# A change to a kernel

A Trainium2 kernel in raw Bass. Each change is traced through the code before it is run; then its result is given, and at the end why.

## The inputs

From the reference program:

~~~python
kernel_name = 'mk_cond_resid_d4_seqx_r4_8ca259'
~~~

The reference program's inputs, by name, type and shape:

~~~text
x: float32 [64, 64, 512]
itok_B_0_3: int32 [64]
itok_B_0_6: int32 [64]
itok_B_0_7: int32 [64]
itok_B_1_198: int32 [64]
L0_cond_W_base: float32 [512, 512]
L0_cond_Wt: float32 [512, 512]
L0_cond_A: float32 [4, 16, 512]
L0_cond_B_w: float32 [4, 512, 16]
L0_cond_Wp: float32 [512, 512]
L0_cond_scaling: float32 [4]
L1_cond_W: float32 [512, 512]
L1_cond_A: float32 [8, 16, 512]
L1_cond_Bm: float32 [8, 512, 16]
L1_cond_scalings: float32 [8]
L2_cond_weights: float32 [8, 64, 64]
L3_cond_weights: float32 [200, 64, 64]
~~~

## The kernel

This version passes the check below. Parts that the changes do not touch are left out, as marked.

~~~python
from contextlib import ExitStack
import concourse.bass as bass
from concourse import mybir
ALU = mybir.AluOpType
ACT = mybir.ActivationFunctionType
F32 = mybir.dt.float32
F32R = mybir.dt.float32r
I32 = mybir.dt.int32
PART = 128
BATCH = 64
SEQ = 64
D = 512
RANK = 16
E0 = 4
E1 = 8
E2 = 8
E3 = 200
KC = D // PART
PAIRS = BATCH * SEQ // PART
QUAD = 4
QUADS = PAIRS // QUAD
EARLY_W3 = 25
# ... lines 23 to 25 left out
ZR = 4 * RANK
def p_slot(i):
    return QUAD * (i & 1)
def wait(eng, sem, value):
    if not isinstance(value, int) or value > 0:
        eng.wait_ge(sem, value)
def build(nc, x, e0_ids, e1_ids, e2_ids, e3_ids, w_base, w_t, a0, b0, w_p, s0, w1, a1, b1, s1, w2, w3, out):
    ctx = ExitStack()
    with ctx:
        def sb(name, shape, dt=F32, of=ctx):
            return of.enter_context(nc.sbuf_tensor(name, shape, dt))
        def sem(name):
            return ctx.enter_context(nc.semaphore(name))
        v_table = nc.dram_tensor("v_table", [T0_ROWS + R1, 2 * D], F32, kind="Internal").ap()
        ident = sb("ident", [PART, PART])
        ident2 = sb("ident2", [PART, SEQ])
# ... lines 42 to 48 left out
        w3_rows = sb("w3_rows", [PART, PAIRS], I32)
        first = ExitStack()
        w1_sb = sb("w1_sb", [PART, KC, D], of=first)
        wp_sb = sb("wp_sb", [PART, KC, D], of=first)
        first.close()
        g01 = sb("g01", [PART, 2, KC, D], F32R)
        second = ExitStack()
        wb_sb = sb("wb_sb", [PART, KC, D], of=second)
        wt_sb = sb("wt_sb", [PART, KC, D], of=second)
        second.close()
        xh = [sb(f"xh{n}", [PART, D], F32R) for n in range(2)]
        xl = [sb(f"xl{n}", [PART, D], F32R) for n in range(2)]
        y_rest = [sb(f"y_rest{n}", [PART, D]) for n in range(2)]
        u_sel = [sb(f"u_sel{n}", [PART, KC, 2, ZR], F32R) for n in range(2)]
        third = ExitStack()
        wpT = sb("wpT", [PART, 2, KC, D], F32R, of=third)
        third.close()
        t0_parts = sb("t0_parts", [PART, E1 // 2, 2, D], F32R, of=third)
        third.close()
        o_sb = sb("o_sb", [PART, QUAD, D])
        yy = [sb(f"yy{n}", [PART, KC, 2, PART], F32R) for n in range(2)]
# ... lines 70 to 94 left out
        u_tab = sb("u_tab", [PART, 2, KC, E0 + E1, RANK], F32R)
        w2T = sb("w2T", [PART, E2, SEQ])
        w3_all = sb("w3_all", [PART, PAIRS, SEQ])
        p_mix = sb("p_mix", [PART, 2 * QUAD, 2, PART], F32R)
        w2_diag = [sb(f"w2_diag{u}", [PART, PART]) for u in range(QUAD)]
        x_raw = sb("x_raw", [PART, QUAD, D])
        z = [sb(f"z{n}", [PART, PART], F32R) for n in range(2)]
        z_part = sb("z_part", [PART, 2, PART])
        v_sel = [sb(f"v_sel{u}", [PART, 2, D], F32R) for u in range(QUAD)]
        y_ps = [ctx.enter_context(nc.psum_tensor(f"y_ps{n}", [PART, 2 * D], F32)) for n in range(2)]
        o_ps = [ctx.enter_context(nc.psum_tensor(f"o_ps{n}", [PART, D], F32)) for n in range(2)]
        z_ps = ctx.enter_context(nc.psum_tensor("z_ps", [PART, D], F32))
        p_ps = ctx.enter_context(nc.psum_tensor("p_ps", [PART, D], F32))
        bank = [y_ps[0][:, 0:D], y_ps[0][:, D:], y_ps[1][:, 0:D], y_ps[1][:, D:],
                o_ps[0][:, :], o_ps[1][:, :], z_ps[:, :], p_ps[:, :]]
        ones_set = sem("ones_set")
        ident_set = sem("ident_set")
        ident2_set = sem("ident2_set")
        zero_set = sem("zero_set")
        ids_in, e3_in = sem("ids_in"), sem("e3_in")
        a1_in, w1_in, wb_in = sem("a1_in"), sem("w1_in"), sem("wb_in")
# ... lines 116 to 122 left out
        setup_ps = sem("setup_ps")
        setup_act = sem("setup_act")
        setup_dve = sem("setup_dve")
        table_out = sem("table_out")
        iota_set, code_step, code_set, rows_set = sem("iota_set"), sem("code_step"), sem("code_set"), sem("rows_set")
        w2_placed = sem("w2_placed")
        p_done, ph_set, pl_set = sem("p_done"), sem("ph_set"), sem("pl_set")
        x_in = [sem(f"x_in{h}") for h in range(2)]
        xh_set, xl_set = sem("xh_set"), sem("xl_set")
        y_done, yh_set, yl_set = sem("y_done"), sem("yh_set"), sem("yl_set")
        rest_set = sem("rest_set")
        z_rest, z_rest2 = sem("z_rest"), sem("z_rest2")
        u_placed = sem("u_placed")
        z_done, zh_set, zl_set = sem("z_done"), sem("zh_set"), sem("zl_set")
        v_in = [sem(f"v_in{u}") for u in range(QUAD)]
        v_twice = sem("v_twice")
# ... lines 139 to 143 left out
        ORDER = {"wpT_0": 0, "wpT_1": 1, "wpT_2": 2, "wpT_3": 3, "v0": 4, "a1T": 1, "g1_0": 5, "v0T": 2,
# ... lines 145 to 147 left out
        ACT_STEPS = ["wpT_0", "b0_high", "wpT_1", "wpT_2", "wpT_3", "v0", "a1T", "g1_0", "v0T", "g1_1",
# ... lines 149 to 151 left out
        DVE_STEPS = ["wpT_0", "wpT_1", "wpT_2", "wpT_3", "b0_low", "a1T", "v0T", "g1_0", "g1_1",
# ... lines 153 to 155 left out
        ACT_DONE = {name: n + 1 for n, name in enumerate(ACT_STEPS)}
        DVE_DONE = {name: n + 1 for n, name in enumerate(DVE_STEPS)}
        place = {name: n for n, name in enumerate(ORDER)}
        def bank_of(name):
            return bank[ORDER[name]]
        block = ctx.enter_context(nc.Block())
        @block.sync
        def _(sp):
# ... lines 164 to 172 left out
            sp.dma_start(a1_sb[:, :], a1.rearrange("f r d -> (f r) d")).then_inc(a1_in, 16)
            sp.dma_start(wb_sb[:, :, :], w_base.rearrange("(c p) d -> p c d", p=PART)).then_inc(wb_in, 16)
            sp.dma_start(b1_sb[:, :, :, :], b1.rearrange("e (p s) r -> p e s r", s=KC)).then_inc(b1_in, 16)
            sp.dma_start(s1_sb[:, :], s1.partition_broadcast(PART)).then_inc(b1_in, 16)
            sp.dma_start(a0_sb[:, :], a0.rearrange("e r d -> (e r) d")).then_inc(a0_in, 16)
            sp.dma_start(w2_sb[:, :, :], w2.rearrange("(n g) c d -> (g c) n d", g=2)).then_inc(w2_in, 16)
            sp.dma_start(wt_sb[:, :, :], w_t.rearrange("(c p) d -> p c d", p=PART)).then_inc(wt_in, 16)
            def load(i, h):
                wait(sp, xl_set, QUAD * (i - 1) + 2 * h + 2)
                sp.dma_start(x_raw[:, 2 * h:2 * h + 2, :],
                             x_rows[:, bass.ds(QUAD * i + 2 * h, 2), :]).then_inc(x_in[h], 16)
            def store_last(u):
                sp.wait_ge(o_set, QUAD * (QUADS - 1) + u + 1)
                sp.dma_start(out_rows[:, PAIRS - QUAD + u, :], o_sb[:, u, :]).then_inc(o_out[u // 2], 16)
            def store(i, h):
                sp.wait_ge(o_set, QUAD * i + 2 * h + 2)
                sp.dma_start(out_rows[:, bass.ds(QUAD * i + 2 * h, 2), :],
                             o_sb[:, 2 * h:2 * h + 2, :]).then_inc(o_out[h], 16)
            for h in range(2):
                load(0, h)
            def fetch_v(i, u):
                wait(sp, o_done, QUAD * (i - 1) + u + 1)
                code = sp.value_load(ef_code[0:1, bass.ds(QUAD * i + u, 1)], min_val=0, max_val=(E0 * E1) ** 2 - 1)
                for b in range(2):
                    ef = (code >> (5 * b)) & (E0 * E1 - 1)
                    f = (code >> (5 * b + 2)) & (E1 - 1)
                    for part, row in ((0, ef * RANK), (1, f * RANK + T0_ROWS)):
                        to = 32 * b + 16 * part
                        sp.dma_start(v_sel[u][to:to + RANK, :, :].rearrange("p h d -> p (h d)").bitcast(F32),
                                     v_table[bass.ds(row, RANK), :]).then_inc(v_in[u], 16)
            sp.wait_ge(setup_dve, DVE_DONE["v1_low"])
            sp.dma_start(v_table[T0_ROWS:, :],
# ... lines 205 to 207 left out
                sp.dma_start(v_table[PART * n:PART * n + PART, :],
                             t0_parts[:, n, :, :].rearrange("p h d -> p (h d)").bitcast(F32)).then_inc(table_out, 16)
            sp.wait_ge(table_out, 16 * (1 + E1 // 2))
            sp.wait_ge(zero_set, 7 + QUAD)
            sp.wait_ge(code_set, 1)
            for u in range(QUAD):
                fetch_v(0, u)
            def turn(i):
                for h in range(2):
                    load(i + 1, h)
                    store(i, h)
                    for u in range(2 * h, 2 * h + 2):
                        fetch_v(i + 1, u)
# ... lines 221 to 228 left out
        def _(pool):
            nc.gpsimd.memset(ident[:, :], 0.0).then_inc(ones_set, 1)
            nc.gpsimd.iota(lane[:, :], pattern=[[0, PAIRS]], base=0, channel_multiplier=1).then_inc(iota_set, 1)
            nc.gpsimd.memset(owner[:, :], 1.0).then_inc(ones_set, 1)
            pool.wait_ge(ones_set, 2)
            nc.gpsimd.affine_select(out=ident[:, :], in_=ident[:, :], compare_op=ALU.not_equal, fill=1.0,
                                    base=0, pattern=[[-1, PART]], channel_multiplier=1).then_inc(ident_set, 1)
            nc.gpsimd.affine_select(out=owner[:, :], in_=owner[:, :], compare_op=ALU.is_ge, fill=0.0,
                                    base=0, pattern=[[-RANK, E1]], channel_multiplier=1).then_inc(ones_set, 1)
            pool.wait_ge(ones_set, 3)
            nc.gpsimd.affine_select(out=owner[:, :], in_=owner[:, :], compare_op=ALU.is_ge, fill=0.0,
                                    base=RANK - 1, pattern=[[RANK, E1]], channel_multiplier=-1).then_inc(ident_set, 1)
            for t in w2_diag:
                nc.gpsimd.memset(t[:, :], 0.0).then_inc(zero_set, 1)
            for t in z:
                nc.gpsimd.memset(t[:, :].bitcast(F32), 0.0).then_inc(zero_set, 1)
            nc.gpsimd.memset(p_mix[:, :, :, :].bitcast(F32), 0.0).then_inc(zero_set, 1)
            def gather_w3(pairs):
                for j in pairs:
                    pool.indirect_dma_start(
                        out=w3_all[:, j, :], out_offset=None, in_=w3_flat,
                        in_offset=bass.IndirectOffsetOnAxis(ap=w3_rows[:, j:j + 1], axis=0)
                    ).then_inc(w3_in[min(j // QUAD, 2)], 16)
            def place_u(i, u):
                code = pool.value_load(ef_code[0:1, bass.ds(QUAD * i + u, 1)], min_val=0, max_val=(E0 * E1) ** 2 - 1)
                for b in range(2):
                    for part, e in ((0, (code >> (5 * b)) & (E0 - 1)), (1, ((code >> (5 * b + 2)) & (E1 - 1)) + E0)):
                        col = 32 * b + 16 * part
                        nc.gpsimd.tensor_copy(
                            u_sel[u % 2][:, :, :, col:col + RANK],
                            u_tab[:, :, :, bass.ds(e, 1), :].rearrange("p h k a r -> p k h (a r)")
                        ).then_inc(u_placed, 1)
# ... lines 261 to 263 left out
            for k in range(KC):
                blk = wb_sb[:, k, PART * k:PART * k + PART]
                nc.gpsimd.tensor_tensor(blk, blk, ident[:, :], ALU.add).then_inc(wb_plus, 1)
            for t in v_sel:
                nc.gpsimd.memset(t[:, 1, :].bitcast(F32), 0.0).then_inc(zero_set, 1)
            gather_w3(range(QUAD, EARLY_W3))
            pool.wait_ge(code_set, 1)
# ... lines 271 to 273 left out
            gather_w3(range(EARLY_W3, PAIRS))
            def turn(i, last=False):
                for u in range(QUAD):
                    if not (last and u >= 2):
                        pool.wait_ge(z_done, QUAD * i + u + 1)
                        place_u(i + (u + 2) // QUAD, (u + 2) % QUAD)
# ... lines 280 to 284 left out
        def _(act):
            def read(name, dst, src):
                act.wait_ge(setup_ps, place[name] + 1)
                nc.scalar.activation(dst, src, ACT.Copy).then_inc(setup_act, 1)
            def read_table(name, first_e, heads, src):
                read(name, u_tab[:, 0, :, first_e:first_e + heads, :].rearrange("p k e r -> p k (e r)"),
                     src.rearrange("p (k r) -> p k r", k=KC))
            def high(dst, src):
                nc.scalar.activation(dst, src, ACT.Copy).then_inc(setup_act, 1)
            for s in range(KC):
                read(f"wpT_{s}", wpT[:, 0, s, :], bank_of(f"wpT_{s}"))
                if s == 0:
                    act.wait_ge(b_scaled, 1)
                    high(b0_by[:, 0, :, :, :], b0_now[:, :, :, :])
            read("v0", v0[:, :], bank_of("v0")[0:R0, :])
            read("a1T", a1T[:, 0, :, :].rearrange("p k r -> p (k r)"), bank_of("a1T"))
            for k in range(KC):
                read(f"g1_{k}", g1[:, 0, k, :], bank_of(f"g1_{k}"))
                if k == 0:
                    read("v0T", v0T[:, 0, :, :, :], bank_of("v0T")[:, 0:KC * R0].rearrange("p (k r) -> p k r", k=KC)
                         .unsqueeze(2).to_broadcast([PART, KC, 2, R0]))
            act.wait_ge(wb_plus, KC)
            for h in range(2):
                high(wb[:, 0, 2 * h:2 * h + 2, :], wb_sb[:, 2 * h:2 * h + 2, :])
            read("a0T", a0T[:, 0, :, :].rearrange("p k r -> p (k r)"), bank_of("a0T")[:, 0:KC * R0])
            act.wait_ge(setup_dve, DVE_DONE["cross"])
            high(cross[:, 0, :, :], cross_all[:, :, :])
            read("v1", v1[:, :].rearrange("p (n s) -> p s n", s=KC),
                 bank_of("v1").rearrange("p (s n) -> p s n", s=KC))
            act.wait_ge(setup_act, ACT_DONE["v1"])
            high(v1_parts[:, 0, :], v1[:, :])
            act.wait_ge(wt_in, 16)
            high(wt[:, 0, :, :], wt_sb[:, :, :])
            read("v0g1", v0g1[:, :], bank_of("v0g1"))
            read("gu1T", gu1T[:, :], bank_of("gu1T"))
            read("g01_0", g01[:, 0, 0, :], bank_of("g01_0"))
            for n in range(E1 // 2):
                act.wait_ge(setup_dve, DVE_DONE[f"t0_{n}"])
                high(t0_parts[:, n, 0, :], t0_sum[:, n % 2, :])
            read_table("gu1", E0, E1, bank_of("gu1"))
            read("u0T", u0T[:, :], bank_of("u0T")[0:R0, :])
            read("g01_1", g01[:, 0, 1, :], bank_of("g01_1"))
            read_table("u0", 0, E0, bank_of("u0")[:, 0:KC * R0])
            read("g01_2", g01[:, 0, 2, :], bank_of("g01_2"))
            def split_x(i, u):
                i, u = i + u // QUAD, u % QUAD
                act.wait_ge(x_in[u // 2], 16 * (i + 1))
                wait(act, y_done, QUAD * i + u - 1)
                nc.scalar.activation(xh[u % 2][:, :], x_raw[:, u, :], ACT.Copy).then_inc(xh_set, 1)
            def high_y(i, u):
                i, u = i + u // QUAD, u % QUAD
                act.wait_ge(y_done, QUAD * i + u + 1)
                wait(act, o_done, QUAD * i + u - 1)
                nc.scalar.activation(yy[u % 2][:, :, 0, :],
                                     y_ps[u % 2][:, :].rearrange("p (k h t) -> p h k t", k=KC, h=2)[:, 0],
                                     ACT.Copy).then_inc(yh_set, 1)
            def high_p(i):
                act.wait_ge(p_done, i + 1)
                wait(act, y_done, QUAD * (i - 1))
                for b in range(2):
                    rows = slice(SEQ * b, SEQ * b + SEQ)
                    nc.scalar.activation(p_mix[rows, bass.ds(p_slot(i), QUAD), 0, rows],
                                         p_ps[rows, 0:QUAD * SEQ].rearrange("p (n d) -> p n d", d=SEQ),
                                         ACT.Copy).then_inc(ph_set, 1)
            def double_v(i, u):
                i, u = i + u // QUAD, u % QUAD
                act.wait_ge(v_in[u], 64 * (i + 1))
                wait(act, o_done, QUAD * (i - 1) + u + 1)
                nc.scalar.activation(v_sel[u][ZR:, 0, :], v_sel[u][0:ZR, 0, :].bitcast(F32),
                                     ACT.Copy).then_inc(v_twice, 1)
            def copy_out(i, u):
                act.wait_ge(o_done, QUAD * i + u + 1)
                wait(act, o_out[u // 2], 16 * i)
                nc.scalar.activation(o_sb[:, u, :], o_ps[u % 2][:, :], ACT.Copy).then_inc(o_set, 1)
            def step(i, u, last):
                high_y_due = not (last and u == QUAD - 1)
                if high_y_due:
                    high_y(i, u + 1)
                act.wait_ge(z_done, QUAD * i + u + 1)
                wait(act, o_done, QUAD * i + u - 1)
                for b in range(2):
                    rows, toks = slice(ZR // 2 * b, ZR // 2 * b + ZR // 2), slice(SEQ * b, SEQ * b + SEQ)
                    nc.scalar.activation(z[u % 2][rows, toks], z_ps[rows, toks], ACT.Copy).then_inc(zh_set, 1)
                if not (last and u >= QUAD - 2):
                    split_x(i, u + 2)
                if u == 1 and not last:
                    high_p(i + 1)
                if high_y_due:
                    double_v(i, u + 1)
                copy_out(i, u)
            act.wait_ge(zero_set, 7 + QUAD)
            act.wait_ge(setup_dve, DVE_DONE["wt_low"])
            high_p(0)
            split_x(0, 0)
            split_x(0, 1)
            read("g01_3", g01[:, 0, 3, :], bank_of("g01_3"))
            act.wait_ge(table_out, 16 * (1 + E1 // 2))
            high_y(0, 0)
            double_v(0, 0)
            for u in range(QUAD):
                step(0, u, False)
            with act.Fori(1, QUADS - 1) as i:
                for u in range(QUAD):
# ... lines 388 to 391 left out
        def _(dve):
            def link(ins):
                steps[0] += 1
                ins.then_inc(code_step, 1)
                dve.wait_ge(code_step, steps[0])
# ... lines 397 to 408 left out
            def scale(n, b_in, b_sb, b_by, s_sb):
                dve.wait_ge(b_in, 32)
                nc.vector.tensor_tensor(b_by[:, :, :, :].rearrange("p s e r -> p e s r"), b_sb[:, :, :, :],
                                        s_sb[:, :].unsqueeze(2).unsqueeze(3).to_broadcast([PART, n, KC, RANK]),
                                        ALU.mult).then_inc(b_scaled, 1)
            def read(name, dst, src, in1, op):
                dve.wait_ge(setup_ps, place[name] + 1)
                nc.vector.tensor_tensor(dst, src, in1, op).then_inc(setup_dve, 1)
            def low(dst, src, high, ready):
                dve.wait_ge(setup_act, ACT_DONE[ready])
                nc.vector.tensor_tensor(dst, src, high.bitcast(F32), ALU.subtract).then_inc(setup_dve, 1)
            def read_low(name, dst, src, high):
                dve.wait_ge(setup_act, ACT_DONE[name])
                read(name, dst, src, high.bitcast(F32), ALU.subtract)
            def read_low_table(name, first_e, heads, src):
                now = u_tab[:, :, :, first_e:first_e + heads, :].rearrange("p h k e r -> p h k (e r)")
                read_low(name, now[:, 1], src.rearrange("p (k r) -> p k r", k=KC), now[:, 0])
# ... lines 426 to 431 left out
            for k in range(KC):
                blk = w1_sb[:, k, PART * k:PART * k + PART]
                nc.vector.tensor_tensor(blk, blk, ident[:, :], ALU.add).then_inc(w1_plus, 1)
            for b in range(2):
                half = slice(SEQ * b, SEQ * b + SEQ)
                nc.vector.tensor_copy(ident2[half, :], ident[half, half]).then_inc(ident2_set, 1)
            read_low("a1T", a1T[:, 1, :, :].rearrange("p k r -> p (k r)"), bank_of("a1T"),
                     a1T[:, 0, :, :].rearrange("p k r -> p (k r)"))
# ... lines 440 to 474 left out
            for n in range(E1 // 2):
                if n >= 2:
                    dve.wait_ge(setup_dve, DVE_DONE[f"t0_{n - 2}_low"])
                read(f"t0_{n}", t0_sum[:, n % 2, :], bank_of(f"t0_{n}"), v0g1[:, :], ALU.add)
                if n > 0:
                    low(t0_parts[:, n - 1, 1, :], t0_sum[:, (n - 1) % 2, :], t0_parts[:, n - 1, 0, :],
                        f"t0_{n - 1}_high")
            low(t0_parts[:, n, 1, :], t0_sum[:, n % 2, :], t0_parts[:, n, 0, :], f"t0_{n}_high")
            def split_x(i, u):
                i, u = i + u // QUAD, u % QUAD
                dve.wait_ge(xh_set, QUAD * i + u + 1)
                wait(dve, y_done, QUAD * i + u - 1)
                nc.vector.tensor_tensor(xl[u % 2][:, :], x_raw[:, u, :], xh[u % 2][:, :].bitcast(F32),
                                        ALU.subtract).then_inc(xl_set, 1)
            def low_y(i, u):
                i, u = i + u // QUAD, u % QUAD
                dve.wait_ge(yh_set, QUAD * i + u + 1)
                wait(dve, o_done, QUAD * i + u - 1)
                y = y_ps[u % 2][:, :].rearrange("p (k h t) -> p h k t", k=KC, h=2)
                rest = y_rest[u % 2][:, :].rearrange("p (k t) -> p k t", k=KC)
                nc.vector.tensor_tensor(rest, y[:, 0], yy[u % 2][:, :, 0, :].bitcast(F32),
                                        ALU.subtract).then_inc(rest_set, 1)
                dve.wait_ge(rest_set, QUAD * i + u + 1)
                nc.vector.tensor_tensor(yy[u % 2][:, :, 1, :], y[:, 1], rest, ALU.add).then_inc(yl_set, 1)
            def low_z(i, u):
                half = ZR // 2
                for b in range(2):
                    rows, toks = slice(half * b, half * b + half), slice(SEQ * b, SEQ * b + SEQ)
                    nc.vector.tensor_tensor(z_part[ZR + half * b:ZR + half * (b + 1), 0, toks], z_ps[rows, toks],
                                            z[u % 2][rows, toks].bitcast(F32), ALU.subtract).then_inc(z_rest, 1)
                for b in range(2):
                    rows, small = slice(half * b, half * b + half), slice(ZR + half * b, ZR + half * b + half)
                    toks = slice(SEQ * b, SEQ * b + SEQ)
                    dve.wait_ge(z_rest, 2 * (QUAD * i + u) + b + 1)
                    nc.vector.tensor_tensor(z_part[small, 1, toks], z_ps[small, toks], z_part[small, 0, toks],
                                            ALU.add).then_inc(z_rest2, 1)
                for b in range(2):
                    rows, small = slice(half * b, half * b + half), slice(ZR + half * b, ZR + half * b + half)
                    toks = slice(SEQ * b, SEQ * b + SEQ)
                    dve.wait_ge(z_rest2, 2 * (QUAD * i + u) + b + 1)
                    nc.vector.tensor_tensor(z[u % 2][small, toks], z_ps[rows, PART + SEQ * b:PART + SEQ * b + SEQ],
                                            z_part[small, 1, toks], ALU.add).then_inc(zl_set, 1)
            def low_p(i):
                dve.wait_ge(ph_set, 2 * (i + 1))
                wait(dve, y_done, QUAD * (i - 1))
                for b in range(2):
                    rows = slice(SEQ * b, SEQ * b + SEQ)
                    now = p_mix[rows, bass.ds(p_slot(i), QUAD), :, rows].rearrange("p n h d -> p h n d")
                    nc.vector.tensor_tensor(now[:, 1],
                                            p_ps[rows, 0:QUAD * SEQ].rearrange("p (n d) -> p n d", d=SEQ),
                                            now[:, 0].bitcast(F32), ALU.subtract).then_inc(pl_set, 1)
            def add_w3(i):
                if isinstance(i, int) and i < 2:
                    dve.wait_ge(w3_in[i], 16 * QUAD)
                else:
                    dve.wait_ge(w3_in[2], 16 * (PAIRS - 2 * QUAD))
                w = w3_all[:, bass.ds(QUAD * i, QUAD), :]
                nc.vector.tensor_tensor(w, w, ident2[:, :].unsqueeze(1).to_broadcast([PART, QUAD, SEQ]),
                                        ALU.add).then_inc(w3_plus, 1)
            def load_g(i):
                return dve.value_load(g_code[0:1, bass.ds(i, 1)], min_val=0, max_val=E2 ** (2 * QUAD) - 1)
            def place_w2(i, code, pairs):
                wait(dve, p_done, i)
                for u in pairs:
                    for b in range(2):
                        g = (code >> (3 * (2 * u + b))) & (E2 - 1)
                        rows = slice(SEQ * b, SEQ * b + SEQ)
                        nc.vector.tensor_copy(w2_diag[u][rows, rows],
                                              w2T[rows, bass.ds(g, 1), :].rearrange("p a c -> p (a c)")
                                              ).then_inc(w2_placed, 1)
            def turn(i, last=False):
                if not last:
                    add_w3(i + 1)
                    code = load_g(i + 1)
                for u in range(QUAD):
                    if not last and u < 2:
                        place_w2(i + 1, code, range(2 * u, 2 * u + 2))
                    if not (last and u == QUAD - 1):
                        low_y(i, u + 1)
                    dve.wait_ge(zh_set, 2 * (QUAD * i + u + 1))
                    low_z(i, u)
                    if not (last and u >= QUAD - 2):
                        split_x(i, u + 2)
                    if u == 1 and not last:
                        low_p(i + 1)
            dve.wait_ge(ident2_set, 2)
            add_w3(0)
            dve.wait_ge(zero_set, 7)
            dve.wait_ge(setup_dve, DVE_DONE["w2T"])
            dve.wait_ge(code_set, 1)
            place_w2(0, load_g(0), range(QUAD))
            read_low_table("gu1", E0, E1, bank_of("gu1"))
            read_low("g01_1", g01[:, 1, 1, :], bank_of("g01_1"), g01[:, 0, 1, :])
            read_low_table("u0", 0, E0, bank_of("u0")[:, 0:KC * R0])
            read_low("g01_2", g01[:, 1, 2, :], bank_of("g01_2"), g01[:, 0, 2, :])
            low_p(0)
            split_x(0, 0)
            split_x(0, 1)
            read_low("g01_3", g01[:, 1, 3, :], bank_of("g01_3"), g01[:, 0, 3, :])
            low_y(0, 0)
            turn(0)
            with dve.Fori(1, QUADS - 1) as i:
                turn(i)
            turn(QUADS - 1, last=True)
        @block.tensor
        def _(pe):
            def free_bank(name):
                last = None
                for before in list(ORDER)[:place[name]]:
                    if ORDER[before] == ORDER[name]:
                        last = before
                if last in ACT_DONE:
                    pe.wait_ge(setup_act, ACT_DONE[last])
                if last in DVE_DONE:
                    pe.wait_ge(setup_dve, DVE_DONE[last])
            def mm(dst, lhsT, rhs, start, stop):
                return nc.tensor.matmul(dst, lhsT, rhs, start=start, stop=stop)
            def product(dst, lhsT, rhs, chunks=KC):
                for k in range(chunks):
                    for a, b in ((0, 0), (0, 1), (1, 0)):
                        last = mm(dst, lhsT(a, k), rhs(b, k), k == 0 and a == b == 0, k == chunks - 1 and a == 1)
                return last
            def flip(name, src, chunks, rows=PART):
                for k in range(chunks):
                    last = nc.tensor.transpose(bank_of(name)[:, rows * k:rows * k + rows],
                                               src[:, PART * k:PART * k + PART], ident[0:rows, 0:rows])
                last.then_inc(setup_ps, 1)
            def g01_rows(t):
                free_bank(f"g01_{t}")
                product(bank_of(f"g01_{t}"), lambda a, k: wb[:, a, k, PART * t:PART * t + PART],
                        lambda b, k: g1[:, b, k, :]).then_inc(setup_ps, 1)
            def keep_warm(count):
                for _ in range(count):
                    nc.tensor.transpose(p_ps[:, 0:PART], ident[:, :], ident[:, :])
# ... lines 609 to 677 left out
            pe.wait_ge(setup_act, ACT_DONE["u0T"])
            flip("u0", u0T, KC, R0)
            g01_rows(2)
            def token_mix(i):
                pe.wait_ge(w2_placed, 2 * QUAD * (i + 1))
                pe.wait_ge(w3_plus, i + 1)
                wait(pe, pl_set, 2 * i)
                for u in range(QUAD):
                    last = mm(p_ps[:, SEQ * u:SEQ * u + SEQ], w2_diag[u][:, :],
                              w3_all[:, bass.ds(QUAD * i + u, 1), :].rearrange("p a d -> p (a d)"), True, True)
                last.then_inc(p_done, 1)
            def mix(i, u):
                i, u = i + u // QUAD, u % QUAD
                pe.wait_ge(xl_set, QUAD * i + u + 1)
                wait(pe, yl_set, QUAD * i + u - 1)
                if u == 0:
                    pe.wait_ge(pl_set, 2 * (i + 1))
                both = p_mix[:, bass.ds(p_slot(i) + u, 1), :, :].rearrange("p a h d -> p (a h d)")
                for k in range(KC):
                    at = 2 * PART * k
                    cols = slice(PART * k, PART * k + PART)
                    mm(y_ps[u % 2][:, at:at + 2 * PART], xh[u % 2][:, cols], both, True, False)
                    last = mm(y_ps[u % 2][:, at:at + PART], xl[u % 2][:, cols],
                              p_mix[:, bass.ds(p_slot(i) + u, 1), 0, :].rearrange("p a d -> p (a d)"), False, True)
                last.then_inc(y_done, 1)
            def step(i, u, last):
                if not (last and u == QUAD - 1):
                    mix(i, u + 1)
                n = u % 2
                pe.wait_ge(yl_set, QUAD * i + u + 1)
                pe.wait_ge(u_placed, 4 * (QUAD * i + u + 1))
                wait(pe, zl_set, 2 * (QUAD * i + u))
                for k in range(KC):
                    done = mm(z_ps[:, 0:2 * PART], u_sel[n][:, k, :, :].rearrange("p h r -> p (h r)"),
                              yy[n][:, k, :, :].rearrange("p h t -> p (h t)"), k == 0, k == KC - 1)
                done.then_inc(z_done, 1)
                if u == 1 and not last:
                    token_mix(i + 1)
                wait(pe, o_set, QUAD * i + u - 1)
                for k in range(KC):
                    mm(o_ps[n][:, :], yy[n][:, k, 0, :], g01[:, 0, k, :], k == 0, False)
                    mm(o_ps[n][:, :], yy[n][:, k, 0, :], g01[:, 1, k, :], False, False)
                    mm(o_ps[n][:, :], yy[n][:, k, 1, :], g01[:, 0, k, :], False, False)
                pe.wait_ge(zl_set, 2 * (QUAD * i + u + 1))
                pe.wait_ge(v_twice, QUAD * i + u + 1)
                mm(o_ps[n][:, :], z[n][:, :], v_sel[u][:, 0, :], False, False)
                mm(o_ps[n][:, :], z[n][:, :], v_sel[u][:, 1, :], False, True).then_inc(o_done, 1)
            pe.wait_ge(setup_act, ACT_DONE["u0T"])
            token_mix(0)
            g01_rows(3)
            pe.wait_ge(setup_dve, DVE_DONE["u0"])
            mix(0, 0)
# ... lines 730 to 737 left out
_INS = ['x', 'itok_B_0_3', 'itok_B_0_6', 'itok_B_0_7', 'itok_B_1_198',
        'L0_cond_W_base', 'L0_cond_Wt', 'L0_cond_A', 'L0_cond_B_w', 'L0_cond_Wp', 'L0_cond_scaling',
        'L1_cond_W', 'L1_cond_A', 'L1_cond_Bm', 'L1_cond_scalings', 'L2_cond_weights', 'L3_cond_weights']
def kernel(**inputs):
# ... lines 742 to 747 left out
    for name in _INS:
        a = _np.ascontiguousarray(inputs[name])
        arrays[f"in_{name}_dram"] = a
        args.append(nc.dram_tensor(f"in_{name}_dram", a.shape, _mybir.dt.from_np(a.dtype), kind="ExternalInput").ap())
    args.append(nc.dram_tensor("out_dram", (BATCH, SEQ, D), F32, kind="ExternalOutput").ap())
# ... lines 753 to 756 left out
~~~

## The check

Each version is built for the chip and then run in the instruction-level simulator with its race detector on. The run must end, and the outputs must be finite and agree with the reference within bounds. A version can fail by a data race, a semaphore race, a deadlock, NaN or inf, wrong values, a read of memory that it has not written, or a refusal by the build. The simulator fills memory that was never written with NaN and refuses most reads of bytes that still belong to an earlier tile.

## Change 1, to the kernel above

~~~diff
--- before.py
+++ after.py
@@ -56,9 +56,6 @@
         wb_sb = sb("wb_sb", [PART, KC, D], of=second)
         wt_sb = sb("wt_sb", [PART, KC, D], of=second)
         second.close()
-        xh = [sb(f"xh{n}", [PART, D], F32R) for n in range(2)]
-        xl = [sb(f"xl{n}", [PART, D], F32R) for n in range(2)]
-        y_rest = [sb(f"y_rest{n}", [PART, D]) for n in range(2)]
         u_sel = [sb(f"u_sel{n}", [PART, KC, 2, ZR], F32R) for n in range(2)]
         third = ExitStack()
         wpT = sb("wpT", [PART, 2, KC, D], F32R, of=third)
@@ -95,17 +92,19 @@
         u_tab = sb("u_tab", [PART, 2, KC, E0 + E1, RANK], F32R)
         w2T = sb("w2T", [PART, E2, SEQ])
         w3_all = sb("w3_all", [PART, PAIRS, SEQ])
-        p_mix = sb("p_mix", [PART, 2 * QUAD, 2, PART], F32R)
-        w2_diag = [sb(f"w2_diag{u}", [PART, PART]) for u in range(QUAD)]
+        p_mix = sb("p_mix", [PART, 2 * QUAD, PART])
+        w2_sel = sb("w2_sel", [PART, QUAD, SEQ])
+        w3_now = sb("w3_now", [PART, QUAD, SEQ])
         x_raw = sb("x_raw", [PART, QUAD, D])
         z = [sb(f"z{n}", [PART, PART], F32R) for n in range(2)]
         z_part = sb("z_part", [PART, 2, PART])
         v_sel = [sb(f"v_sel{u}", [PART, 2, D], F32R) for u in range(QUAD)]
-        y_ps = [ctx.enter_context(nc.psum_tensor(f"y_ps{n}", [PART, 2 * D], F32)) for n in range(2)]
+        y_ps = [ctx.enter_context(nc.psum_tensor(f"y_ps{n}", [PART, D], F32)) for n in range(2)]
+        spare_ps = [ctx.enter_context(nc.psum_tensor(f"spare_ps{n}", [PART, D], F32)) for n in range(2)]
         o_ps = [ctx.enter_context(nc.psum_tensor(f"o_ps{n}", [PART, D], F32)) for n in range(2)]
         z_ps = ctx.enter_context(nc.psum_tensor("z_ps", [PART, D], F32))
         p_ps = ctx.enter_context(nc.psum_tensor("p_ps", [PART, D], F32))
-        bank = [y_ps[0][:, 0:D], y_ps[0][:, D:], y_ps[1][:, 0:D], y_ps[1][:, D:],
+        bank = [y_ps[0][:, :], spare_ps[0][:, :], y_ps[1][:, :], spare_ps[1][:, :],
                 o_ps[0][:, :], o_ps[1][:, :], z_ps[:, :], p_ps[:, :]]
         ones_set = sem("ones_set")
         ident_set = sem("ident_set")
@@ -126,11 +125,9 @@
         table_out = sem("table_out")
         iota_set, code_step, code_set, rows_set = sem("iota_set"), sem("code_step"), sem("code_set"), sem("rows_set")
         w2_placed = sem("w2_placed")
-        p_done, ph_set, pl_set = sem("p_done"), sem("ph_set"), sem("pl_set")
+        p_done, p_set = sem("p_done"), sem("p_set")
         x_in = [sem(f"x_in{h}") for h in range(2)]
-        xh_set, xl_set = sem("xh_set"), sem("xl_set")
         y_done, yh_set, yl_set = sem("y_done"), sem("yh_set"), sem("yl_set")
-        rest_set = sem("rest_set")
         z_rest, z_rest2 = sem("z_rest"), sem("z_rest2")
         u_placed = sem("u_placed")
         z_done, zh_set, zl_set = sem("z_done"), sem("zh_set"), sem("zl_set")
@@ -178,7 +175,7 @@
             sp.dma_start(w2_sb[:, :, :], w2.rearrange("(n g) c d -> (g c) n d", g=2)).then_inc(w2_in, 16)
             sp.dma_start(wt_sb[:, :, :], w_t.rearrange("(c p) d -> p c d", p=PART)).then_inc(wt_in, 16)
             def load(i, h):
-                wait(sp, xl_set, QUAD * (i - 1) + 2 * h + 2)
+                wait(sp, y_done, QUAD * (i - 1) + 2 * h + 2)
                 sp.dma_start(x_raw[:, 2 * h:2 * h + 2, :],
                              x_rows[:, bass.ds(QUAD * i + 2 * h, 2), :]).then_inc(x_in[h], 16)
             def store_last(u):
@@ -208,7 +205,7 @@
                 sp.dma_start(v_table[PART * n:PART * n + PART, :],
                              t0_parts[:, n, :, :].rearrange("p h d -> p (h d)").bitcast(F32)).then_inc(table_out, 16)
             sp.wait_ge(table_out, 16 * (1 + E1 // 2))
-            sp.wait_ge(zero_set, 7 + QUAD)
+            sp.wait_ge(zero_set, 3 + QUAD)
             sp.wait_ge(code_set, 1)
             for u in range(QUAD):
                 fetch_v(0, u)
@@ -238,11 +235,9 @@
             pool.wait_ge(ones_set, 3)
             nc.gpsimd.affine_select(out=owner[:, :], in_=owner[:, :], compare_op=ALU.is_ge, fill=0.0,
                                     base=RANK - 1, pattern=[[RANK, E1]], channel_multiplier=-1).then_inc(ident_set, 1)
-            for t in w2_diag:
-                nc.gpsimd.memset(t[:, :], 0.0).then_inc(zero_set, 1)
             for t in z:
                 nc.gpsimd.memset(t[:, :].bitcast(F32), 0.0).then_inc(zero_set, 1)
-            nc.gpsimd.memset(p_mix[:, :, :, :].bitcast(F32), 0.0).then_inc(zero_set, 1)
+            nc.gpsimd.memset(p_mix[:, :, :], 0.0).then_inc(zero_set, 1)
             def gather_w3(pairs):
                 for j in pairs:
                     pool.indirect_dma_start(
@@ -326,26 +321,21 @@
             read("g01_1", g01[:, 0, 1, :], bank_of("g01_1"))
             read_table("u0", 0, E0, bank_of("u0")[:, 0:KC * R0])
             read("g01_2", g01[:, 0, 2, :], bank_of("g01_2"))
-            def split_x(i, u):
-                i, u = i + u // QUAD, u % QUAD
-                act.wait_ge(x_in[u // 2], 16 * (i + 1))
-                wait(act, y_done, QUAD * i + u - 1)
-                nc.scalar.activation(xh[u % 2][:, :], x_raw[:, u, :], ACT.Copy).then_inc(xh_set, 1)
             def high_y(i, u):
                 i, u = i + u // QUAD, u % QUAD
                 act.wait_ge(y_done, QUAD * i + u + 1)
                 wait(act, o_done, QUAD * i + u - 1)
                 nc.scalar.activation(yy[u % 2][:, :, 0, :],
-                                     y_ps[u % 2][:, :].rearrange("p (k h t) -> p h k t", k=KC, h=2)[:, 0],
+                                     y_ps[u % 2][:, :].rearrange("p (k t) -> p k t", k=KC),
                                      ACT.Copy).then_inc(yh_set, 1)
-            def high_p(i):
-                act.wait_ge(p_done, i + 1)
+            def copy_p(i):
+                act.wait_ge(p_done, 2 * QUAD * (i + 1))
                 wait(act, y_done, QUAD * (i - 1))
                 for b in range(2):
                     rows = slice(SEQ * b, SEQ * b + SEQ)
-                    nc.scalar.activation(p_mix[rows, bass.ds(p_slot(i), QUAD), 0, rows],
+                    nc.scalar.activation(p_mix[rows, bass.ds(p_slot(i), QUAD), rows],
                                          p_ps[rows, 0:QUAD * SEQ].rearrange("p (n d) -> p n d", d=SEQ),
-                                         ACT.Copy).then_inc(ph_set, 1)
+                                         ACT.Copy).then_inc(p_set, 1)
             def double_v(i, u):
                 i, u = i + u // QUAD, u % QUAD
                 act.wait_ge(v_in[u], 64 * (i + 1))
@@ -357,26 +347,21 @@
                 wait(act, o_out[u // 2], 16 * i)
                 nc.scalar.activation(o_sb[:, u, :], o_ps[u % 2][:, :], ACT.Copy).then_inc(o_set, 1)
             def step(i, u, last):
-                high_y_due = not (last and u == QUAD - 1)
-                if high_y_due:
-                    high_y(i, u + 1)
                 act.wait_ge(z_done, QUAD * i + u + 1)
                 wait(act, o_done, QUAD * i + u - 1)
                 for b in range(2):
                     rows, toks = slice(ZR // 2 * b, ZR // 2 * b + ZR // 2), slice(SEQ * b, SEQ * b + SEQ)
                     nc.scalar.activation(z[u % 2][rows, toks], z_ps[rows, toks], ACT.Copy).then_inc(zh_set, 1)
-                if not (last and u >= QUAD - 2):
-                    split_x(i, u + 2)
-                if u == 1 and not last:
-                    high_p(i + 1)
-                if high_y_due:
+                if u == 2 and not last:
+                    copy_p(i + 1)
+                if not (last and u == QUAD - 1):
+                    high_y(i, u + 1)
+                if not (last and u == QUAD - 1):
                     double_v(i, u + 1)
                 copy_out(i, u)
-            act.wait_ge(zero_set, 7 + QUAD)
+            act.wait_ge(zero_set, 3 + QUAD)
             act.wait_ge(setup_dve, DVE_DONE["wt_low"])
-            high_p(0)
-            split_x(0, 0)
-            split_x(0, 1)
+            copy_p(0)
             read("g01_3", g01[:, 0, 3, :], bank_of("g01_3"))
             act.wait_ge(table_out, 16 * (1 + E1 // 2))
             high_y(0, 0)
@@ -480,22 +465,12 @@
                     low(t0_parts[:, n - 1, 1, :], t0_sum[:, (n - 1) % 2, :], t0_parts[:, n - 1, 0, :],
                         f"t0_{n - 1}_high")
             low(t0_parts[:, n, 1, :], t0_sum[:, n % 2, :], t0_parts[:, n, 0, :], f"t0_{n}_high")
-            def split_x(i, u):
-                i, u = i + u // QUAD, u % QUAD
-                dve.wait_ge(xh_set, QUAD * i + u + 1)
-                wait(dve, y_done, QUAD * i + u - 1)
-                nc.vector.tensor_tensor(xl[u % 2][:, :], x_raw[:, u, :], xh[u % 2][:, :].bitcast(F32),
-                                        ALU.subtract).then_inc(xl_set, 1)
             def low_y(i, u):
                 i, u = i + u // QUAD, u % QUAD
                 dve.wait_ge(yh_set, QUAD * i + u + 1)
                 wait(dve, o_done, QUAD * i + u - 1)
-                y = y_ps[u % 2][:, :].rearrange("p (k h t) -> p h k t", k=KC, h=2)
-                rest = y_rest[u % 2][:, :].rearrange("p (k t) -> p k t", k=KC)
-                nc.vector.tensor_tensor(rest, y[:, 0], yy[u % 2][:, :, 0, :].bitcast(F32),
-                                        ALU.subtract).then_inc(rest_set, 1)
-                dve.wait_ge(rest_set, QUAD * i + u + 1)
-                nc.vector.tensor_tensor(yy[u % 2][:, :, 1, :], y[:, 1], rest, ALU.add).then_inc(yl_set, 1)
+                nc.vector.tensor_tensor(yy[u % 2][:, :, 1, :], y_ps[u % 2][:, :].rearrange("p (k t) -> p k t", k=KC),
+                                        yy[u % 2][:, :, 0, :].bitcast(F32), ALU.subtract).then_inc(yl_set, 1)
             def low_z(i, u):
                 half = ZR // 2
                 for b in range(2):
@@ -514,52 +489,39 @@
                     dve.wait_ge(z_rest2, 2 * (QUAD * i + u) + b + 1)
                     nc.vector.tensor_tensor(z[u % 2][small, toks], z_ps[rows, PART + SEQ * b:PART + SEQ * b + SEQ],
                                             z_part[small, 1, toks], ALU.add).then_inc(zl_set, 1)
-            def low_p(i):
-                dve.wait_ge(ph_set, 2 * (i + 1))
-                wait(dve, y_done, QUAD * (i - 1))
-                for b in range(2):
-                    rows = slice(SEQ * b, SEQ * b + SEQ)
-                    now = p_mix[rows, bass.ds(p_slot(i), QUAD), :, rows].rearrange("p n h d -> p h n d")
-                    nc.vector.tensor_tensor(now[:, 1],
-                                            p_ps[rows, 0:QUAD * SEQ].rearrange("p (n d) -> p n d", d=SEQ),
-                                            now[:, 0].bitcast(F32), ALU.subtract).then_inc(pl_set, 1)
             def add_w3(i):
                 if isinstance(i, int) and i < 2:
                     dve.wait_ge(w3_in[i], 16 * QUAD)
                 else:
                     dve.wait_ge(w3_in[2], 16 * (PAIRS - 2 * QUAD))
-                w = w3_all[:, bass.ds(QUAD * i, QUAD), :]
-                nc.vector.tensor_tensor(w, w, ident2[:, :].unsqueeze(1).to_broadcast([PART, QUAD, SEQ]),
+                wait(dve, p_done, 2 * QUAD * i)
+                nc.vector.tensor_tensor(w3_now[:, :, :], w3_all[:, bass.ds(QUAD * i, QUAD), :], ident2[:, :].unsqueeze(1).to_broadcast([PART, QUAD, SEQ]),
                                         ALU.add).then_inc(w3_plus, 1)
             def load_g(i):
                 return dve.value_load(g_code[0:1, bass.ds(i, 1)], min_val=0, max_val=E2 ** (2 * QUAD) - 1)
             def place_w2(i, code, pairs):
-                wait(dve, p_done, i)
+                wait(dve, p_done, 2 * QUAD * i)
                 for u in pairs:
                     for b in range(2):
                         g = (code >> (3 * (2 * u + b))) & (E2 - 1)
                         rows = slice(SEQ * b, SEQ * b + SEQ)
-                        nc.vector.tensor_copy(w2_diag[u][rows, rows],
+                        nc.vector.tensor_copy(w2_sel[rows, u, :],
                                               w2T[rows, bass.ds(g, 1), :].rearrange("p a c -> p (a c)")
                                               ).then_inc(w2_placed, 1)
             def turn(i, last=False):
-                if not last:
-                    add_w3(i + 1)
-                    code = load_g(i + 1)
                 for u in range(QUAD):
-                    if not last and u < 2:
-                        place_w2(i + 1, code, range(2 * u, 2 * u + 2))
+                    dve.wait_ge(zh_set, 2 * (QUAD * i + u + 1))
+                    low_z(i, u)
                     if not (last and u == QUAD - 1):
                         low_y(i, u + 1)
-                    dve.wait_ge(zh_set, 2 * (QUAD * i + u + 1))
-                    low_z(i, u)
-                    if not (last and u >= QUAD - 2):
-                        split_x(i, u + 2)
-                    if u == 1 and not last:
-                        low_p(i + 1)
+                    if u == 0 and not last:
+                        add_w3(i + 1)
+                        code = load_g(i + 1)
+                    if u < 2 and not last:
+                        place_w2(i + 1, code, range(2 * u, 2 * u + 2))
             dve.wait_ge(ident2_set, 2)
             add_w3(0)
-            dve.wait_ge(zero_set, 7)
+            dve.wait_ge(zero_set, 3)
             dve.wait_ge(setup_dve, DVE_DONE["w2T"])
             dve.wait_ge(code_set, 1)
             place_w2(0, load_g(0), range(QUAD))
@@ -567,9 +529,6 @@
             read_low("g01_1", g01[:, 1, 1, :], bank_of("g01_1"), g01[:, 0, 1, :])
             read_low_table("u0", 0, E0, bank_of("u0")[:, 0:KC * R0])
             read_low("g01_2", g01[:, 1, 2, :], bank_of("g01_2"), g01[:, 0, 2, :])
-            low_p(0)
-            split_x(0, 0)
-            split_x(0, 1)
             read_low("g01_3", g01[:, 1, 3, :], bank_of("g01_3"), g01[:, 0, 3, :])
             low_y(0, 0)
             turn(0)
@@ -678,27 +637,26 @@
             pe.wait_ge(setup_act, ACT_DONE["u0T"])
             flip("u0", u0T, KC, R0)
             g01_rows(2)
-            def token_mix(i):
+            def token_ready(i):
                 pe.wait_ge(w2_placed, 2 * QUAD * (i + 1))
                 pe.wait_ge(w3_plus, i + 1)
-                wait(pe, pl_set, 2 * i)
+                wait(pe, p_set, 2 * i)
+            def token_mix(i):
                 for u in range(QUAD):
-                    last = mm(p_ps[:, SEQ * u:SEQ * u + SEQ], w2_diag[u][:, :],
-                              w3_all[:, bass.ds(QUAD * i + u, 1), :].rearrange("p a d -> p (a d)"), True, True)
-                last.then_inc(p_done, 1)
+                    for b in range(2):
+                        rows = slice(SEQ * b, SEQ * b + SEQ)
+                        mm(p_ps[rows, SEQ * u:SEQ * u + SEQ], w2_sel[rows, u, :], w3_now[rows, u, :],
+                           True, True).then_inc(p_done, 1)
             def mix(i, u):
                 i, u = i + u // QUAD, u % QUAD
-                pe.wait_ge(xl_set, QUAD * i + u + 1)
+                pe.wait_ge(x_in[u // 2], 16 * (i + 1))
                 wait(pe, yl_set, QUAD * i + u - 1)
                 if u == 0:
-                    pe.wait_ge(pl_set, 2 * (i + 1))
-                both = p_mix[:, bass.ds(p_slot(i) + u, 1), :, :].rearrange("p a h d -> p (a h d)")
+                    pe.wait_ge(p_set, 2 * (i + 1))
                 for k in range(KC):
-                    at = 2 * PART * k
                     cols = slice(PART * k, PART * k + PART)
-                    mm(y_ps[u % 2][:, at:at + 2 * PART], xh[u % 2][:, cols], both, True, False)
-                    last = mm(y_ps[u % 2][:, at:at + PART], xl[u % 2][:, cols],
-                              p_mix[:, bass.ds(p_slot(i) + u, 1), 0, :].rearrange("p a d -> p (a d)"), False, True)
+                    last = mm(y_ps[u % 2][:, cols], x_raw[:, u, cols],
+                              p_mix[:, bass.ds(p_slot(i) + u, 1), :].rearrange("p a d -> p (a d)"), True, True)
                 last.then_inc(y_done, 1)
             def step(i, u, last):
                 if not (last and u == QUAD - 1):
@@ -706,12 +664,14 @@
                 n = u % 2
                 pe.wait_ge(yl_set, QUAD * i + u + 1)
                 pe.wait_ge(u_placed, 4 * (QUAD * i + u + 1))
+                if u == 2 and not last:
+                    token_ready(i + 1)
                 wait(pe, zl_set, 2 * (QUAD * i + u))
                 for k in range(KC):
                     done = mm(z_ps[:, 0:2 * PART], u_sel[n][:, k, :, :].rearrange("p h r -> p (h r)"),
                               yy[n][:, k, :, :].rearrange("p h t -> p (h t)"), k == 0, k == KC - 1)
                 done.then_inc(z_done, 1)
-                if u == 1 and not last:
+                if u == 2 and not last:
                     token_mix(i + 1)
                 wait(pe, o_set, QUAD * i + u - 1)
                 for k in range(KC):
@@ -723,6 +683,7 @@
                 mm(o_ps[n][:, :], z[n][:, :], v_sel[u][:, 0, :], False, False)
                 mm(o_ps[n][:, :], z[n][:, :], v_sel[u][:, 1, :], False, True).then_inc(o_done, 1)
             pe.wait_ge(setup_act, ACT_DONE["u0T"])
+            token_ready(0)
             token_mix(0)
             g01_rows(3)
             pe.wait_ge(setup_dve, DVE_DONE["u0"])
~~~

### Trace

1. The diff, in order.
 - SBUF: `xh`, `xl`, `y_rest` go. `p_mix` becomes [128, 8, 128] F32. `w2_diag` gives way to `w2_sel` [128,4,64], and `w3_now` [128,4,64] is new.
 - PSUM: `y_ps` shrinks to one bank each, and `spare_ps` takes the other two.
 - Semaphores: `ph_set`/`pl_set` become `p_set`; `xh_set`, `xl_set`, `rest_set` go.
 - SP: `load` waits on `y_done`; the `zero_set` thresholds fall by 4.
 - Pool: four memsets go.
 - ACT: `split_x` goes, `high_p` becomes `copy_p`, `step` is reordered.
 - DVE: `low_y` is one op, `low_p` goes, `add_w3` writes `w3_now`, `place_w2` writes `w2_sel`, `turn` is reordered.
 - PE: `token_ready`/`token_mix` use 64-row products with one `p_done` each; `mix` is one fp32 product per k.

2. Space. Per partition, removals are xh 4096 + xl 4096 + y_rest 4096 + p_mix 4096 + w2_diag 2048 bytes; additions are 2048. SBUF shrinks. PSUM has y 2, spare 2, o 2, z 1, p 1, which is 8 banks. In the `bank` list the names are what is used, so nothing depends on the order of allocation. However, `first`, `second` and `third` reuse addresses: `first.close()` is followed by `g01`, `second.close()` by what came next. Formerly `wb_sb`/`wt_sb` (8192 bytes each, 16384 in all) were overlaid by xh, xl, y_rest (12288) and then u_sel.

3. Does the moved overlay create a hazard? `u_sel` is 4*2*64*4 = 2048 bytes each, 4096 for two. After the change u_sel takes bytes 0-4095 of the second region, which is `wb_sb` k=0,1. Then `third` begins at 4096: `wpT` is 2*4*512*4 = 16384 bytes, covering 4096-20479, so it overlaps wb_sb from 4096 to 8191 and all of wt_sb, 8192-16383. Before the change, u_sel sat at 12288-16383 and `wpT` began at 16384, just past wt_sb. The xh/xl/y_rest/u_sel set was exactly 16384 bytes.

4. Is wpT live together with wb_sb and wt_sb? SP issues `sp.dma_start(wb_sb...)` early with no wait printed before it, and `wt_sb` after it. ACT writes `wpT[:, 0, s, :]` in the first setup steps and DVE its low half. `wb_sb` is read later: Pool adds ident into it, and ACT copies `wb[:, 0, ...]` from it after `wpT`, `v0`, `a1T` and `g1`. So the wb DMA writes bytes 4096-8191, which are wpT's first two chunks of half 0, while wpT is written and read by PE for v0. The DMA into wb_sb waits on nothing that covers wpT's readers. Does some printed line order it? The SP lines before are left out (164-172), but SP would have to wait for wpT's last reader, v0.

5. Correction on whether the overlay is the real layout. `first.close()` releases w1_sb and wp_sb and the next `sb` is `g01` of 16384 bytes, the exact total of those two; `second.close()` is followed by exactly 16384 bytes; `third.close()` comes twice, with wpT of 16384 bytes and t0_parts of 4*2*512*4 = 16384 bytes. Exact sizes show stack allocation, freed bytes going to the next tensor. After the second `third.close()` come `o_sb` 8192 and `yy` 2*4096, again 16384. So the layout in step 3 holds, as the diff touches none of the lines from `u_sel` to `yy`.

6. wt_sb tested. Its DMA `sp.dma_start(wt_sb[:, :, :], w_t...)` is followed by `high(wt[:, 0, :, :], wt_sb...)` behind `act.wait_ge(wt_in, 16)`. In the new layout wt_sb bytes 8192-16383 are wpT offsets 4096-12287: half 0 chunks 2 and 3 and half 1 chunks 0 and 1. The printed SP lines from a1 to wt carry no wait. ACT and DVE write wpT from `setup_ps`, which follows the wp load. Could wpT be finished before wb arrives? Pool adds into wb_sb diagonals after a `wb_in` wait, and ACT reads wb after g1; if the load landed first, wpT's writes destroy wb rows 2,3; if it lands after, it destroys wpT. Either order loses data unless wb's load waits for v0's products. DMA and engine accesses are ordered only by waits or explicit drains, and what follows from them; a completion semaphore tells when data landed, per the Trainium skill's DMA page.

7. Also t0_parts at 4096-20479 overlays wb_sb and wt_sb. t0 parts come after `v0g1`, and DVE `wt_low` is in an elided list; `high(wt...)` precedes t0 highs on ACT. o_sb and yy lie there too, later. These are secondary. u_sel over wb_sb k=0,1: Pool's first `place_u` is in elided lines, after `code_set`.

8. PE operand checks. `mm(p_ps[rows, ...], w2_sel[rows, u, :], w3_now[rows, u, :])`: for b=1 the operands start at partition 64 with K=64, M=64, output partitions 64-127, so row and column tiles match. Tiles (0,0) and (64,64) are different row tiles writing one bank, but different quadrants. The tensor-engine and PSUM pages put the collision per bank and quadrant. `start=True` clears only its own quadrants, and each is a single product. fp32 operands throughout: legal.

9. Zeros and counts. `zero_set`: 2 z + 1 p_mix = 3, then 4 v_sel, 7; thresholds 3 and 3+QUAD agree. p_mix off-diagonals are zeroed before `copy_p` by that wait. `p_done`: 8 per quad; `copy_p(0)` waits 8, `place_w2(1)` and `add_w3(1)` wait 8, `token_ready(1)` waits w2_placed 16, w3_plus 2, p_set 2. All agree.

10. Cycle check at turn 0. PE step(0,0) runs mix(0,1), needs yl_set 1, gives z_done 1; ACT copies z (zh 2), then high_y(0,1); DVE low_z, then low_y(0,1). ACT `high_y(0,1)` needs y_done 2, issued before z_done 1: met. At u=2, PE needs token_ready(1), given by DVE after its u=1 pass, which needs zh_set 4 and yh_set 3, y_done 3 from step(0,1)'s mix(0,2): met. token_mix(1) after z_done 3; ACT copy_p(1) at u=2, p_set 4; mix(1,0) in step(0,3) waits p_set 4: met, with mix(0,3) already issued in step(0,2).

11. x reuse. `load(1,0)` waits y_done 2, after both reads of x_raw slots 0-1. `copy_p(i)` waits y_done 4(i-1), freeing the slot two quads back. `y_ps[0]` shares no bank with spare; mix(0,2) waits yl_set 1, and yl implies yh read: closed. Setup uses of y_ps banks before mix(0,0) rest on elided ORDER names and the `setup_dve` `u0` wait.

12. Ranking. The loop is sound on the printed lines. The first fault is in setup: with 12288 bytes of filler gone from the second region, wpT shares bytes 4096-16383 of it with wb_sb and wt_sb, whose loads no printed line holds back behind wpT's use. The detector would meet the unordered DMA write and ACT write of wpT, on every schedule. The forecast is a data race; the left-out SP lines and the allocator's placement are the remaining doubt, and wrong values the alternative.

Verdict before the run: it fails with a data race (chance of passing: 12 in 100).

### Result

The version failed with a data race.

~~~text
RaceCondition: Single-core race (core 0)
WRITE(wpT) without proper synchronization with prior op WRITE(wb_sb) that updates wb_in to 16, but this WRITE only waited on wb_in >= 0. The prior op is SDMA packets on HWDGE queue of SP (qSPDynamicHW) engines 0,1,2,3,4,5,6,7,8,9,10,11,12,13,14,15 (#10 on engine 0).
Prior Instruction I-62 :  SP DMACopy out=[dt.float32@wb_sb_set:[[2048, 128], [512, 4], [1, 512]]] in=[dt.float32@in_L0_cond_W_base_dram_set:[[512, 128], [65536, 4], [1, 512]]] queue=qSPDynamicHW mode=Copy oob_is_err=True cce_op=AluOpType.bypass single_packet=False ant_dge_precooked=True  update:S[wb_in]+=16
Current Instruction I-1671 : ACT Activation wait:S[setup_ps]>=1 out=[dt.float32r@wpT_set:[[4096, 128], [1, 512]]] in=[dt.float32@y_ps0_set:[[512, 128], [1, 512]], 0, 1, 0] func=ActivationFunctionType.Copy  update:S[setup_act]++1
~~~

## Trying a fix

Steps 3 to 6 found it. WRITE(wb_sb) is SP's I-62, raising wb_in by 16; WRITE(wpT) is ACT's I-1671, waiting only for setup_ps 1. A repair must return wpT to byte 16384; 6 * D unused fp32 elements before u_sel supply the lost 12288 bytes.

~~~diff
--- before.py
+++ after.py
@@ -57,4 +57,5 @@
         wt_sb = sb("wt_sb", [PART, KC, D], of=second)
         second.close()
+        sb("setup_gap", [PART, 6 * D])
         u_sel = [sb(f"u_sel{n}", [PART, KC, 2, ZR], F32R) for n in range(2)]
         third = ExitStack()
~~~

With the gap, u_sel, wpT, t0_parts, o_sb and yy regain their passing addresses, and the total stays 4096 bytes per partition below the first kernel. The loop counts agree. The risk is a hidden fault: mix(0, 1) no longer waits for xl_set, which also stood behind DVE's read of g01_2, and that bank is not printed. A pass is more likely. Chance of passing: 77 in 100.

The patched version passed the check.

The run confirms the gap; it was not run on a chip. The patch cures the fault without adding a wait and gives up 12288 of the 16384 bytes that the change saved. "A repair must return wpT to byte 16384" is too strong: keeping `wb_sb` and `wt_sb` out of the released scope would also separate them from `wpT`. The suspected race at `mix(0, 1)` did not show; its bank rests on left-out lines.

## Why change 1 failed

A released scope hands its bytes to the tensors allocated next. In the passing kernel `xh`, `xl`, `y_rest` and the two `u_sel` filled the released 16384 bytes exactly; only that filler protected `wpT`.

On a chip (not run), ACT copies `wb_sb` after writing `wpT` on the same queue, so a load that lands before that write would lose its chunks 2 and 3, and one that lands after the write but before the last reader of `wpT` would corrupt `wpT`. The Trainium skill's DMA page makes the completion semaphore the ordering.

The trace in hindsight. The forecast was right. Steps 3 to 6 decided it; their sizes recount correctly, and the message confirms the placement that step 5 inferred. Step 8 is too sure in "The tensor-engine and PSUM pages put the collision per bank and quadrant". That rule stands on the PSUM page, which also quotes a guide that different row tiles cannot access one bank at once, though its measured case is one bank and quadrant. The patched version keeps those products, and its simulator pass does not settle that for a chip.

Step 6's "Either order loses data" is too strong, because a load that happened to land after the last reader of `wpT` would lose nothing to that overlap, though no wait would ensure it. Step 6's "follows the wp load" and parts of steps 7 and 11 rested on left-out lines. Of the further overlaps in step 7, the patched version moves `t0_parts` clear of both tensors, while `u_sel` lies over chunks 2 and 3 of `wt_sb`, as in the first kernel.

To carry over. When a change deletes or resizes buffers allocated after a released scope, recompute which later tensor lands on the released bytes, and check that its first write waits for the released tensors' loads and last reads.
